# A change to a kernel

A Trainium2 kernel in raw Bass. Each change is traced through the code before it is run; then its result is given, and at the end why.

## The inputs

From the reference program:

~~~python
kernel_name = 'mk_perceiver_d1_seqx_r4_5c6122'
~~~

The reference program's inputs, by name, type and shape:

~~~text
x: float32 [8, 64, 256]
ctx_1024: float32 [8, 1601, 256]
L0_xattn_Wq: float32 [256, 256]
L0_xattn_bq: float32 [256]
L0_xattn_Wk: float32 [256, 256]
L0_xattn_bk: float32 [256]
L0_xattn_Wv: float32 [256, 256]
L0_xattn_bv: float32 [256]
L0_xattn_Wo: float32 [256, 256]
L0_xattn_bo: float32 [256]
L0_attn_key: float32 [4, 512, 256]
L0_attn_value: float32 [4, 512, 256]
L0_attn_in_proj_weight: float32 [768, 256]
L0_attn_out_proj_weight: float32 [256, 256]
L0_ffn_Wg: float32 [256, 8]
L0_ffn_bg: float32 [8]
L0_ffn_W1: float32 [8, 256, 1024]
L0_ffn_b1: float32 [8, 1024]
L0_ffn_W2: float32 [8, 1024, 256]
L0_ffn_b2: float32 [8, 256]
~~~

## The kernel

This version passes the check below. Parts that the changes do not touch are left out, as marked.

~~~python
from contextlib import ExitStack
import concourse.bass as bass
from concourse import mybir
F32 = mybir.dt.float32
F32R = mybir.dt.float32r
BF16 = mybir.dt.bfloat16
ACT = mybir.ActivationFunctionType
ALU = mybir.AluOpType
AX = mybir.AxisListType
P = 128
B, Q, D = 8, 64, 256
S = 1601
H, DK = 16, 16
DC = D // P
HG = P // DK
G = H // HG
PAIRS = HG // 2
TOK = B * Q
TT = TOK // P
KT = -(-S // P)
ROWS = [min(P, S - P * k) for k in range(KT)]
CW = 402
CH = [0, 400, 800, S - CW]
NC = len(CH)
EDGE = [0] + [c + CW for c in CH]
ROW_TILES = 2
RT = P // ROW_TILES
RH = HG // ROW_TILES
E, HID = 8, 1024
HC = HID // P
EPS = 1e-5
SCALE = 0.25
FAR = -1e30
STEPS = 2 * KT
CONST_DMAS, LATE_DMAS = 2, 7
CONSTS_MADE = 3
RING_BANKS = range(2, 7)
LATE_BANKS = range(4, 7)
SUM_PIECES = 4
K_UNITS = G * NC
PIECES = 4
PIECE = DC * HID // PIECES
K_AT = {k: [k] for k in range(K_UNITS)}
V_AT = {3: [0, 1]} | {k: [k - 2] for k in range(4, KT)}
def in_order(counts):
    return {k: range(sum(n for j, n in counts.items() if j < k), sum(n for j, n in counts.items() if j <= k))
            for k in counts}
M_PAIRS = K_UNITS * PAIRS // ROW_TILES
M_AT = in_order({1: 2, 2: 2, 3: 2, 4: 1, 5: 2, 6: 2, 7: 1, 8: 2, 9: 2})
SPLIT_AT = {2: (1, 3), 6: (2, 0), 8: (2, 1), 11: (2, 2)}
FIRST_ORDER = [
# ... lines 52 to 59 left out
    [("M", 12), ("M", 13), ("V", 5), ("V", 6), ("M", 14), ("M", 15)],
    [("V", 7), ("V", 8), ("V", 9), ("X", 0), ("X", 1), ("V", 10)],
]
FIRST_STEPS = len(FIRST_ORDER)
FIRST_SPLIT = {1: [(0, 1)], 2: [(0, 2)], 4: [(0, 3)], 9: [(1, 0)]}
FIRST_V_SPLIT_AT = 2
SPLIT_BY_POOL = [(0, 2), (0, 3)]
WARM_UP = (6, 8)
FIRST_TILE_SPLIT = {0: (1, 1), 1: (1, 2)}
REST_STATS_AT = 0
REST_CHAIN = {3: ["p1"], 5: ["r1"], 6: ["p2"], 8: ["r2"], 9: ["p3"], 11: ["r3"], 13: ["bias"]}
SHIFT_AT = KT - 1
FIND_SHIFT_AT = KT - 3
OWN_V = {0: 11, 1: 12}
LAST_V_AT = 1
CHAIN_AT = {3: ["y1"], 5: ["xt1"], 6: ["qk", "v"], 8: ["s0"], 10: ["st00", "st01"], 12: ["s1"], 13: ["st10", "st11"],
            15: ["o0"], 16: ["o1"], 18: ["y2"], 20: ["xt2"], 21: ["router"], 24: ["gt"], 25: ["b2"]}
CHAIN_AT_LAST = {2: ["y1"], 4: ["xt1"], 5: ["qk", "v"], 7: ["s0"], 8: ["st00", "st01"], 10: ["s1"],
                 11: ["st10", "st11"], 12: ["o0", "o1"], 14: ["y2"], 16: ["xt2"], 17: ["router"], 19: ["gt"],
                 20: ["b2"]}
CHAIN_ALONE = {1: ["y1"], 2: ["xt1"], 3: ["qk"], 5: ["s0", "s1", "v"], 6: ["st00", "st01"], 7: ["st10", "st11"],
               8: ["o0", "o1"], 9: ["y2"], 11: ["xt2"], 12: ["router"], 15: ["gt"], 16: ["b2"]}
ALONE_BANKS = [6, 2, 7, 3]
DONE_TILES = TT - 1
FIRST_HIDDEN = {0: [0, 1], 1: [2], 3: [3, 4], 9: [5, 6], 11: [7]}
FIRST_SPLIT_H = {0: [0, 1], 2: [2], 6: [3], 7: [4], 10: [5], 11: [6], 12: [7]}
FIRST_OUTPUT = {1: [0], 2: [1], 8: [2, 3, 4], 11: [5], 12: [6, 7]}
SECOND_HI_AT, SECOND_LO_AT = 4, 7
EXP_FROM, EXP_TO = 5, (7, 12)
LAST_ROWS_AT = 13
SPLIT_W_AT = [5, 6, 7, 8, 9, 10, 11, 12]
def both_tiles(pairs):
    return [("M", ROW_TILES * u + r) for u in pairs for r in range(ROW_TILES)]
READ_BY_ACT = {"p1", "p2", "p3", "v", "V", "VL", "X", "xt1", "qk", "st00", "st01", "st10", "st11", "xt2", "router", "gt"}
class Units:
    def __init__(self, before, batch_after, chain, own=True, after_shift=len(V_AT[SHIFT_AT]), banks=RING_BANKS,
                 late_banks=None):
        chain = chain or {}
        self.chain = chain
        self.after_shift = after_shift
        self.before = before
        self.at = {}
        self.ahead = {}
# ... lines 103 to 112 left out
        self.bank = [late_banks[n % len(late_banks)] if late_banks and n >= self.early else banks[n % len(banks)]
                     for n in range(len(order))]
    def counts(self, n):
        a = sum(self.by_act[:n])
        return n, a, n - a
    def bank_of(self, n):
        return self.bank[n]
    def total(self):
        return self.counts(len(self.by_act))
    def wait_filled(self, eng, sem, n):
        eng.wait_ge(sem, self.before[0] + n + 1)
    def wait_read_act(self, eng, by_act, kind):
        n = next(n for s in range(STEPS) for n, k, _ in self.at[s] if k == kind)
        eng.wait_ge(by_act, self.before[1] + self.counts(n + 1)[1])
    def wait_shift(self, eng, by_act, bi):
        if bi == 0:
            eng.wait_ge(by_act, self.before[1] - self.after_shift)
        else:
            n = max(n for s in range(KT) for n, kind, _ in self.at[s] if kind == "X")
            eng.wait_ge(by_act, self.before[1] + self.counts(n + 1)[1])
    def wait_keys(self, eng, by_dve, bi):
        if bi == 0:
            eng.wait_ge(by_dve, self.before[2])
        else:
            n = max(n for s in range(KT) for n, kind, _ in self.at[s] if kind == "K")
            eng.wait_ge(by_dve, self.before[2] + self.counts(n + 1)[2])
    def wait_free(self, eng, by_act, by_dve, n):
        same = [m for m in range(n) if self.bank[m] == self.bank[n]]
        if not same:
            if n == 0 and not (isinstance(self.before[1], int) and self.before[1] == 0):
                eng.wait_ge(by_act, self.before[1])
                eng.wait_ge(by_dve, self.before[2])
            return
        a, d = self.counts(same[-1] + 1)[1:]
        if self.by_act[same[-1]]:
            eng.wait_ge(by_act, self.before[1] + a)
        else:
            eng.wait_ge(by_dve, self.before[2] + d)
    def wait_early(self, eng, by_act, by_dve):
        a, d = self.counts(self.early)[1:]
        eng.wait_ge(by_act, self.before[1] + a)
        eng.wait_ge(by_dve, self.before[2] + d)
def alternate(a, b):
    row = []
    while a or b:
        row += a[:1] + b[:1]
        a, b = a[1:], b[1:]
    return row
def step_units(k, own, following, chain):
    m = both_tiles(M_AT.get(k, [])) if following else []
    if following and k == SHIFT_AT:
        m = [("X", g) for g in range(G)]
    others = [("K", u) for u in K_AT.get(k, [])] if following else []
    others += [(c, 0) for c in chain]
    row = m + others
    ahead = len(m[:ROW_TILES])
    row += [("VL", OWN_V[k])] if own and k in OWN_V else []
    row += [("V", u) for u in V_AT.get(k, [])] if following else []
    return ahead, row
def unit_of_max(u):
    c, rest = divmod(u, G * PAIRS)
    g, rest = divmod(rest, PAIRS)
    i, r = divmod(rest, ROW_TILES)
    width = EDGE[c + 1] - EDGE[c]
    return c, g, r * (PAIRS // ROW_TILES) + i, width + width % 2
def add(a, b, times=1):
    return tuple(x + times * y for x, y in zip(a, b))
# ... lines 180 to 187 left out
    prologue.bank = [RING_BANKS[n % len(RING_BANKS)] for n in range(len(order))]
# ... lines 189 to 191 left out
    def middle(t):
        return Units(add(start, middle_total, t - 1), 2, CHAIN_AT)
# ... lines 194 to 196 left out
PROLOGUE, FIRST, MIDDLE, LAST, TAIL = runs()
def perceiver_kernel(nc, x, ctx_t, w_t, wg_t, biases, bo_row, bg_row, w1, b1, w2, b2, eye, masks, causal, out):
    stack = ExitStack()
    with stack:
        def sem(name):
            return stack.enter_context(nc.semaphore(name))
        def sb(name, shape, dt=F32, where=stack):
            return where.enter_context(nc.sbuf_tensor(name, shape, dt))
# ... lines 205 to 253 left out
        earlier = sb("earlier", [P, E, E])
# ... lines 255 to 295 left out
        bank = stack.enter_context(nc.psum_tensor("bank", [P, 8, 512], F32))
        O = 7
# ... lines 298 to 323 left out
        filled = sem("filled")
        read_act = sem("read_act")
        read_dve = sem("read_dve")
# ... lines 327 to 329 left out
        exp_done = sem("exp_done")
# ... lines 331 to 342 left out
        xn2_split = sem("xn2_split")
        negmax_ready = sem("negmax_ready")
        gates_ready = sem("gates_ready")
        tile_done = sem("tile_done")
        w_in = [sem(f"w_in{i}") for i in range(2)]
        w_hi_done = sem("w_hi_done")
        w_split = sem("w_split")
        h_psum = sem("h_psum")
        h_ready = sem("h_ready")
        h_split = sem("h_split")
        y_chunk = sem("y_chunk")
        y_taken = sem("y_taken")
        y_bank = sem("y_bank")
        stored = sem("stored")
        block = stack.enter_context(nc.Block())
        def chunk_of_all(e, c):
            return (e + 1) * HC + c
        def score_bank(b, k):
            return ROW_TILES * (k % 2) if isinstance(b, int) and b == B - 1 else 0
        def is_first(b):
            return isinstance(b, int) and b == 0
        def split_lo(engine, eng, b, c):
            eng.wait_ge(ctx_hi_done, b * NC + c + 1)
            engine.tensor_tensor(ctx_lo[:, :, EDGE[c]:EDGE[c + 1]], ctx_raw[:, c % 2, :, 0:EDGE[c + 1] - EDGE[c]],
                                 ctx_hi[:, :, EDGE[c]:EDGE[c + 1]].bitcast(F32),
                                 ALU.subtract).then_inc(ctx_lo_done, 1)
        def sum_probabilities(engine, eng, b, k, s, pieces):
            n = b * KT + k
            eng.wait_ge(exp_done, n + 1)
            if k == 0 and not is_first(b):
                eng.wait_ge(denom_done, b)
            if k > 0:
                eng.wait_ge(summed, n)
            for i in range(pieces):
                cols = slice(i * G * 512 // pieces, (i + 1) * G * 512 // pieces)
                acc = prob_sum[0:ROWS[k], cols] if k else zero[:, 0:1].broadcast_to([P, G * 512 // pieces])
                ins = engine.tensor_tensor(prob_sum[0:ROWS[k], cols], probs[0:ROWS[k], s % 2, cols], acc[0:ROWS[k]],
                                           ALU.add)
            ins.then_inc(summed, 1)
        @block.sync
        def _(sp):
            sp.dma_start(x_all[:, 0:1, :], x[:, 0:1, :]).then_inc(x_in, 16)
            def load(b, c):
                if not (is_first(b) and c < 2):
                    sp.wait_ge(ctx_lo_done, b * NC + c - 1)
                sp.dma_start(ctx_raw[:, c % 2, :, 0:EDGE[c + 1] - EDGE[c]],
                             ctx_t[b, :, :, EDGE[c]:EDGE[c + 1]]).then_inc(ctx_in[c % 2], 16)
            def load_expert(e, i):
                sp.dma_start(raw_sb[i][:, 0], w1[e]).then_inc(w_in[i], 16)
                sp.dma_start(raw_sb[i][:, 1], w2[e]).then_inc(w_in[i], 16)
# ... lines 393 to 408 left out
            with sp.Fori(1, TT) as t:
                for bi in range(2):
                    for c in range(NC):
                        load(2 * t + bi, c)
            sp.wait_ge(scores_done, (B - 1) * KT + LAST_V_AT + 2)
            load_expert(0, 0)
            load_expert(1, 1)
            with sp.Fori(1, E // 2) as p:
                for i in range(2):
                    sp.wait_ge(w_split, (2 * p + i - 1) * 2 * PIECES)
                    load_expert(2 * p + i, i)
            for t in range(TT):
# ... lines 421 to 424 left out
        def _(pool):
# ... lines 426 to 431 left out
            def inverse_root(n, first=0, width=1):
                pool.wait_ge(stats_ready, n)
                at = slice(first, first + width)
                nc.gpsimd.tensor_tensor(rstd[:, at], var_eps[:, at], neg_half[:, at],
                                        ALU.pow).then_inc(rstd_ready, 1)
# ... lines 437 to 445 left out
            pool.wait_ge(rstd_ready, 1)
            def tile(t, more, chain):
                for s in range(STEPS):
                    bi, k = divmod(s, KT)
                    b = 2 * t + bi
                    if not more == bi == 1:
                        sum_probabilities(nc.gpsimd, pool, b, k, s, SUM_PIECES)
                    if t == 0 and s == REST_STATS_AT:
                        inverse_root(2, 1, TT - 1)
                    if "y1" in chain.get(s, []):
                        inverse_root(2 * t + 1)
                    if "y2" in chain.get(s, []):
                        inverse_root(2 * t + 2)
# ... lines 459 to 465 left out
        def _(act):
            def split_hi(b, c):
                act.wait_ge(ctx_in[c % 2], 16 * (2 * b + c // 2 + 1))
                nc.scalar.activation(ctx_hi[:, :, EDGE[c]:EDGE[c + 1]], ctx_raw[:, c % 2, :, 0:EDGE[c + 1] - EDGE[c]],
                                     ACT.Copy).then_inc(ctx_hi_done, 1)
            def queries_hi(src, t):
                for g in range(G):
                    nc.scalar.activation(q_hi[:, 2 * t:2 * t + 2, g, :],
                                         src[:, g * P:g * P + P].rearrange("p (b q) -> p b q", b=2),
                                         ACT.Identity, bias=bias_sb[:, 0, g:g + 1]).then_inc(q_hi_done, 1)
            def unit(units, n, kind, u, t, b, parity):
                if kind[0] == "r" and kind != "router":
                    units.wait_filled(act, filled, n)
                    queries_hi(bank[:, units.bank_of(n), :], int(kind[1]))
                    return
                if kind in ("M", "bias", "y1", "s0", "s1", "o0", "o1", "y2", "b2"):
                    return
                src = bank[:, units.bank_of(n), :]
                units.wait_filled(act, filled, n)
                if kind == "K":
                    c, g = divmod(u, G)
                    nc.scalar.activation(k_hi[parity][:, g, EDGE[c]:EDGE[c + 1]], src[:, EDGE[c] - CH[c]:CW],
                                         ACT.Identity, bias=bias_sb[:, 1, g:g + 1]).then_inc(k_hi_done, 1)
                elif kind in ("V", "VL"):
                    nc.scalar.activation(v_sb[0:ROWS[u], u * D:u * D + D], src[0:ROWS[u], 0:D],
                                         ACT.Copy).then_inc(read_act, 1)
                elif kind == "X":
                    nc.scalar.activation(shift_rows[:, parity, u, :], src, ACT.Copy,
                                         scale=1.0 / RT).then_inc(read_act, 1)
                elif kind == "xt1" or kind[0] == "p":
                    nc.scalar.activation(xn_t[:, :, :].rearrange("p c n -> p (c n)"), src[:, 0:D],
                                         ACT.Copy).then_inc(read_act, 1)
                elif kind == "qk":
                    nc.scalar.activation(k2_t[:, :, :], src[:, G * P:2 * G * P].rearrange("p (g n) -> p g n", g=G),
                                         ACT.Copy)
                    nc.scalar.activation(q2_t[:, :, :], src[:, 0:G * P].rearrange("p (g n) -> p g n", g=G),
                                         ACT.Copy, scale=SCALE).then_inc(read_act, 1)
                elif kind == "v":
                    nc.scalar.activation(v2[:, :], src[:, 0:D], ACT.Copy).then_inc(read_act, 1)
                elif kind.startswith("st"):
                    bi, g = int(kind[2]), int(kind[3])
                    rows = slice(bi * Q, bi * Q + Q)
                    nc.scalar.activation(probs2[rows, g * 512:g * 512 + 512], src[rows, :], ACT.Exp)\
                        .then_inc(read_act, 1)
                elif kind == "xt2":
                    nc.scalar.activation(xn_t[:, :, :].rearrange("p c n -> p (c n)"), src[:, 0:D],
                                         ACT.Copy).then_inc(read_act, 1)
                    act.wait_ge(read_act, units.before[1] + units.counts(n + 1)[1])
                    nc.scalar.activation(xn2_hi[:, :, bass.ds(t * P, P)], xn_t[:, :, :], ACT.Copy)\
                        .then_inc(xn2_hi_done, 1)
                elif kind == "router":
                    act.wait_ge(negmax_ready, t + 1)
                    nc.scalar.activation(logits[:, :], src[:, 0:E], ACT.Exp, bias=row_max[:, :],
                                         accum_out=row_sum[:, :]).then_inc(read_act, 1)
                elif kind == "gt":
                    nc.scalar.activation(gates_t[:, :], src[0:E, 0:P], ACT.Copy).then_inc(read_act, 1)
            def step(units, s, t, b, parity):
                for n, kind, u in units.at[s]:
                    if not (kind == "X" and units is not PROLOGUE):
                        unit(units, n, kind, u, t, b, parity)
            def prepare(k):
                for b, c in FIRST_SPLIT.get(k, []):
                    split_hi(b, c)
                if k == FIRST_V_SPLIT_AT:
                    act.wait_ge(v_weights_in, 16)
                    weights_hi(1, wv_hi)
                step(PROLOGUE, k, 0, 0, 0)
            def weights_hi(w, dst):
                nc.scalar.activation(dst[:, :, :], w_raw[:, w], ACT.Copy).then_inc(weights_hi_done, 1)
# ... lines 535 to 548 left out
            def split_w(i, count, j):
                w, part = divmod(j, PIECES)
                if j == 0:
                    act.wait_ge(w_in[i], count)
                at = slice(part * PIECE, part * PIECE + PIECE)
                nc.scalar.activation(w_hi[i][:, w, at], raw_sb[i][:, w, at], ACT.Copy).then_inc(w_hi_done, 1)
            def gelu(e, c, n, at, width, wait):
                act.wait_ge(h_psum, n + 1)
                if wait:
                    act.wait_ge(h_split, n - 1)
                nc.scalar.activation(h_raw[:, c % 2, 0:width], bank[:, at, 0:width],
                                     ACT.Gelu, bias=b1_sb[:, bass.ds(e, 1), c:c + 1].rearrange("p a b -> p (a b)"))\
                    .then_inc(h_ready, 1)
            def tile(t, units, more):
                for s in range(STEPS):
                    bi, k = divmod(s, KT)
                    b = 2 * t + bi
                    n = b * KT + k
                    if k == SHIFT_AT:
                        for m, kind, u in units.at[s][:units.ahead[s]]:
                            unit(units, m, kind, u, t - 1, b + 1, (bi + 1) % 2)
                    act.wait_ge(scores_done, n + 1)
                    if not (is_first(b) and k < 2):
                        act.wait_ge(pv_done, n - 1)
                        act.wait_ge(summed, n - 1)
                    nc.scalar.activation(probs[0:ROWS[k], s % 2, :].rearrange("p (g n) -> p g n", g=G),
                                         bank[0:ROWS[k], score_bank(b, k):score_bank(b, k) + ROW_TILES, :], ACT.Exp,
                                         scale=SCALE).then_inc(exp_done, 1)
                    step(units, s, t - 1, b + 1, (bi + 1) % 2)
                    if more == bi == 1 and k in SPLIT_W_AT:
                        split_w(0, 32, SPLIT_W_AT.index(k))
                    if k in SPLIT_AT and (more == 2 or more > bi and SPLIT_AT[k][0] == 1):
                        split_hi(b + SPLIT_AT[k][0], SPLIT_AT[k][1])
                    if is_first(b) and k in FIRST_TILE_SPLIT:
                        split_hi(*FIRST_TILE_SPLIT[k])
            tile(0, FIRST, 2)
            for t in range(1, TT - 1):
                tile(t, MIDDLE(t), 2)
            tile(TT - 1, LAST, 1)
            act.wait_ge(late_in, LATE_DMAS * 16)
            def alone(s):
                for m, kind, u in TAIL.at[s]:
                    unit(TAIL, m, kind, u, TT - 1, B, 0)
            def use_table(function):
                nc.scalar.activation(warm[:, :], zero[:, :], function)
            use_table(ACT.Gelu)
            for s in range(LAST_ROWS_AT):
                if s == EXP_FROM:
                    use_table(ACT.Exp)
                alone(s)
                if s in EXP_TO:
                    use_table(ACT.Gelu)
                for c in FIRST_HIDDEN.get(s, []):
                    gelu(0, c, c, c % 2, DONE_TILES * P, c >= 2)
                if s == SECOND_HI_AT:
                    for j in range(PIECES):
                        split_w(1, 32, j)
            def last_rows():
                for c in range(HC):
                    alone(LAST_ROWS_AT + c)
                    gelu(0, c, chunk_of_all(0, c), c % 3, P, True)
                    if c < PIECES:
                        split_w(1, 32, PIECES + c)
            def experts(p, more):
                for i in range(2):
                    e = 2 * p + i
# ... lines 615 to 630 left out
        def _(dve):
            links = [0, 0]
            def link(ins):
                links[0] += 1
                ins.then_inc(dve_step, 1)
                dve.wait_ge(dve_step, links[1] + links[0])
            def statistics(src, at=0):
                link(nc.vector.bn_stats(stats[:, at, :], src))
                nc.vector.memset(unused[:, :], 0.0)
                link(nc.vector.bn_aggr(mean_var[:, at, :], stats[:, at, :]))
            def normalize(dst, src, n, done, at=0):
                dve.wait_ge(rstd_ready, n)
                nc.vector.tensor_scalar(dst, src, mean_var[:, at, 0:1], rstd[:, at:at + 1], ALU.subtract,
                                        ALU.mult).then_inc(done, 1)
            def own_heads(src, read, count):
                both = src.rearrange("p (w s q) -> p w s q", w=2 * G, s=2)
                link(nc.vector.tensor_scalar(odd, both[:, :, 1, :], mask_sb[:, HG + 1:HG + 2], None, ALU.mult))
                nc.vector.scalar_tensor_tensor(out=own, in0=both[:, :, 0, :], scalar=mask_sb[:, HG:HG + 1],
                                               in1=odd, op0=ALU.mult, op1=ALU.add).then_inc(read, 1)
                dve.wait_ge(read, count)
            def divide_heads(dst, done):
                link(nc.vector.reciprocal(own[:, G:2 * G, :], own[:, G:2 * G, :]))
                nc.vector.tensor_tensor(dst, own[:, 0:G, :], own[:, G:2 * G, :], ALU.mult).then_inc(done, 1)
            def on_diagonal(dst, values, done):
                nc.vector.tensor_tensor(dst, ident[:, :].unsqueeze(1).broadcast_to([P, G * PAIRS, P]),
                                        values.unsqueeze(2).broadcast_to([P, G * PAIRS, P]), ALU.mult).then_inc(done, 1)
            def spread_own_queries(bi, dst):
                nc.vector.tensor_tensor(
                    dst[:, :, :, :], q2_t[:, :, bi * Q:bi * Q + Q].unsqueeze(2).broadcast_to([P, G, HG, Q]),
                    mask_sb[:, 0:HG].unsqueeze(1).unsqueeze(3).broadcast_to([P, G, HG, Q]),
                    ALU.mult).then_inc(qbd2_ready, 1)
            def spread_queries(b, parity, which=None):
                mask = row_mask[:, :].unsqueeze(1).unsqueeze(3).broadcast_to([P, G, RH, Q])
                for part, dst, done in ((q_hi, qbd_hi, qbd_hi_ready), (q_lo, qbd_lo, qbd_ready)):
                    if which and dst is not which:
                        continue
                    values = part[:, bass.ds(b, 1)].rearrange("p b g q -> p (b g) q").bitcast(F32)
                    nc.vector.tensor_tensor(dst[:, parity], values.unsqueeze(2).broadcast_to([P, G, RH, Q]),
                                            mask, ALU.mult).then_inc(done, 1)
            def queries_lo(src, t, done):
                dve.wait_ge(q_hi_done, G * t + G)
                for g in range(G):
                    nc.vector.scalar_tensor_tensor(
                        out=q_lo[:, 2 * t:2 * t + 2, g, :], in0=src[:, g * P:g * P + P].rearrange("p (b q) -> p b q", b=2),
                        scalar=bias_sb[:, 0, g:g + 1], in1=q_hi[:, 2 * t:2 * t + 2, g, :].bitcast(F32), op0=ALU.add,
                        op1=ALU.subtract).then_inc(q_split if g < G - 1 else done, 1)
            bias_added = FIRST.before[2] + FIRST.counts(1 + next(n for s in range(STEPS) for n, kind, _ in FIRST.at[s]
                                                                 if kind == "bias"))[2]
            def unit(units, n, kind, u, t, b, parity):
                src = bank[:, units.bank_of(n), :]
                if kind[0] == "r" and kind != "router":
                    queries_lo(src, int(kind[1]), read_dve)
                    return
                if kind == "K":
                    c, g = divmod(u, G)
                    dve.wait_ge(k_hi_done, b * K_UNITS + u + 1)
                    nc.vector.scalar_tensor_tensor(
                        out=k_lo[parity][:, g, EDGE[c]:EDGE[c + 1]], in0=src[:, EDGE[c] - CH[c]:CW],
                        scalar=bias_sb[:, 1, g:g + 1], in1=k_hi[parity][:, g, EDGE[c]:EDGE[c + 1]].bitcast(F32),
                        op0=ALU.add, op1=ALU.subtract).then_inc(read_dve, 1)
                elif kind == "router":
                    units.wait_filled(dve, filled, n)
                    nc.vector.tensor_reduce(row_max[:, :], src[:, 0:E], AX.X, ALU.max, negate=True)\
                        .then_inc(negmax_ready, 1)
                elif kind == "xt2":
                    dve.wait_ge(xn2_hi_done, t + 1)
                    nc.vector.tensor_tensor(xn2_lo[:, :, bass.ds(t * P, P)], xn_t[:, :, :],
                                            xn2_hi[:, :, bass.ds(t * P, P)].bitcast(F32), ALU.subtract)\
                        .then_inc(xn2_split, 1)
                if kind in READ_BY_ACT or kind == "K":
                    return
                units.wait_filled(dve, filled, n)
                if kind == "M":
                    c, g, j, width = unit_of_max(u)
                    nc.vector.tensor_reduce(maxes[:, g * PAIRS + j, c:c + 1], src[:, 0:width], AX.X,
                                            ALU.max).then_inc(read_dve, 1)
                elif kind == "bias":
                    dve.wait_ge(xn_ready, TT)
                    nc.vector.tensor_tensor(x_all[:, :, :], x_all[:, :, :],
                                            src[:, 0:D].unsqueeze(1).broadcast_to([P, TT, D]), ALU.add)\
                        .then_inc(read_dve, 1)
                elif kind in ("y1", "y2"):
                    if kind == "y1":
                        dve.wait_ge(read_dve, bias_added)
                    x_tile = x_all[:, bass.ds(t, 1), :].rearrange("p a n -> p (a n)")
                    nc.vector.tensor_tensor(x1[:, :], src[:, 0:D], x_tile if kind == "y1" else x1[:, :],
                                            ALU.add).then_inc(read_dve, 1)
                elif kind in ("s0", "s1"):
                    nc.vector.tensor_tensor(masked[:, :, :], src.rearrange("p (n k) -> p n k", k=Q),
                                            causal_sb[:, :].unsqueeze(1).broadcast_to([P, G * PAIRS, Q]),
                                            ALU.add).then_inc(read_dve, 1)
                elif kind in ("o0", "o1"):
                    bi = int(kind[1])
                    own_heads(src, read_dve, units.before[2] + units.counts(n + 1)[2])
                    divide_heads(o2_t[:, :, bi * Q:bi * Q + Q], o2_ready)
                elif kind == "b2":
                    x_tile = x_all[:, bass.ds(t, 1), :].rearrange("p a n -> p (a n)")
                    nc.vector.tensor_tensor(x_tile, x1[:, :], src[:, 0:D], ALU.add).then_inc(read_dve, 1)
                    nc.vector.memset(unused[:, :], 0.0).then_inc(tile_done, 1)
            def after_units(units, s, *kinds):
                for n, kind, _ in units.at[s]:
                    if kinds and kind not in kinds:
                        continue
                    if kind in ("y1", "y2", "s0", "s1"):
                        dve.wait_ge(read_dve, units.before[2] + units.counts(n + 1)[2])
                    if kind in ("y1", "y2"):
                        statistics(x1[:, :])
# ... lines 738 to 743 left out
            def route(units, t):
                units.wait_read_act(dve, read_act, "router")
                link(nc.vector.reciprocal(row_sum[:, :], row_sum[:, :]))
                link(nc.vector.tensor_scalar(logits[:, :], logits[:, :], row_sum[:, :], None, ALU.mult))
# ... lines 748 to 758 left out
            def chain_between(units, s, t):
# ... lines 760 to 764 left out
                if "qk" in before:
                    units.wait_read_act(dve, read_act, "qk")
                    spread_own_queries(0, qbd2)
                    if units is TAIL:
                        spread_own_queries(1, qbd2_alone)
                if "st01" in before and units is not TAIL:
                    units.wait_read_act(dve, read_act, "st01")
                    spread_own_queries(1, qbd2)
                if "router" in before:
                    route(units, t)
            def variances(first, last):
                for t in range(first, last):
                    statistics(x_all[:, t, :], t)
                nc.vector.tensor_scalar(var_eps[:, first:last], mean_var[:, first:last, 1], EPS, None,
                                        ALU.add).then_inc(stats_ready, 1)
# ... lines 780 to 782 left out
            def find_shift():
                link(nc.vector.tensor_reduce(neg_max[:, :], maxes[:, :, :], AX.X, ALU.max, negate=True))
                on_diagonal(shift[:, :, :], neg_max[:, :], shift_ready)
            def prepare(k):
                if k == FIRST_STEPS - 1:
                    dve.wait_ge(read_dve, PROLOGUE.total()[2])
                    find_shift()
                    queries_lo(bank[:, 1, :], 0, q_split)
                    dve.wait_ge(q_split, G)
                    spread_queries(0, 0, qbd_lo)
                for b, c in FIRST_SPLIT.get(k, []):
                    if (b, c) not in SPLIT_BY_POOL:
                        split_lo(nc.vector, dve, b, c)
                for n, kind, u in PROLOGUE.at[k]:
                    unit(PROLOGUE, n, kind, u, 0, 0, 0)
# ... lines 798 to 810 left out
            nc.vector.tensor_copy(ident_bf[:, :], ident[:, :])
            link(nc.vector.memset(earlier[:, :, :], 0.0))
            for e in range(1, E):
                nc.vector.memset(earlier[:, e, 0:e], 1.0)
            dve.wait_ge(bo_psum, 1)
            link(nc.vector.tensor_tensor(bo_all[:, :], bank[0:1, O, 0:D], bo_sb[:, :], ALU.add))
            def split_w(i, n, j):
                w, part = divmod(j, PIECES)
                at = slice(part * PIECE, part * PIECE + PIECE)
                dve.wait_ge(w_hi_done, n + 1)
                nc.vector.tensor_tensor(w_lo[i][:, w, at], raw_sb[i][:, w, at], w_hi[i][:, w, at].bitcast(F32),
                                        ALU.subtract).then_inc(w_split, 1)
            last_rest = max(n for s in range(KT) for n, kind, _ in FIRST.at[s] if kind[0] == "r")
            rest_queries_read = FIRST.before[2] + FIRST.counts(last_rest + 1)[2]
            def tile(t, units, more, chain):
                for s in range(STEPS):
                    bi, k = divmod(s, KT)
                    b = 2 * t + bi
                    if more == bi == 1:
                        sum_probabilities(nc.vector, dve, b, k, s, 1)
                    if k == 0 and more > bi:
                        if not is_first(b):
                            dve.wait_ge(scores_done, b * KT)
                            dve.wait_ge(q_split, G + TT - 1)
                            dve.wait_ge(read_dve, rest_queries_read)
                        spread_queries(b + 1, (bi + 1) % 2)
                    if k == 1 and not is_first(b):
                        dve.wait_ge(denom_done, b)
                        at = (bi + 1) % 2 * Q
                        own_heads(bank[:, O, :], o_read, b)
                    if k == FIND_SHIFT_AT and more > bi:
                        n = max(n for j in range(s) for n, kind, _ in units.at[j] if kind == "M")
                        dve.wait_ge(read_dve, units.before[2] + units.counts(n + 1)[2])
                        find_shift()
                    for m, kind, u in units.at[s]:
                        unit(units, m, kind, u, t - 1, b + 1, (bi + 1) % 2)
                    if k == 1 and not is_first(b):
                        divide_heads(o_t[:, :, at:at + Q], o_ready)
                    after_units(units, s)
                    if chain:
                        chain_between(units, s, t - 1)
                    if t == 0 and s == REST_STATS_AT:
                        dve.wait_ge(rest_in, 16)
                        variances(1, TT)
                    for kind in units.chain.get(s + 1, []):
                        if kind[0] == "p":
                            tile_of = int(kind[1])
                            if tile_of > 1:
                                n = next(n for j in range(s) for n, kind, _ in units.at[j] if kind == f"p{tile_of - 1}")
                                units.wait_filled(dve, filled, n)
                            normalize(xn[:, :], x_all[:, tile_of, :], 2, xn_ready, tile_of)
                    if is_first(b) and k in FIRST_TILE_SPLIT:
                        split_lo(nc.vector, dve, *FIRST_TILE_SPLIT[k])
                    if k - 1 in SPLIT_AT and (more == 2 or more > bi and SPLIT_AT[k - 1][0] == 1):
                        split_lo(nc.vector, dve, b + SPLIT_AT[k - 1][0], SPLIT_AT[k - 1][1])
                    if more == bi == 1 and k in SPLIT_W_AT:
                        split_w(0, SPLIT_W_AT.index(k), SPLIT_W_AT.index(k))
            tile(0, FIRST, 2, False)
            for t in range(1, TT - 1):
                tile(t, MIDDLE(t), 2, True)
            tile(TT - 1, LAST, 1, True)
            dve.wait_ge(denom_done, B)
            own_heads(bank[:, O, :], o_read, B)
            divide_heads(o_t[:, :, Q:2 * Q], o_ready)
            def gated_sum(e, first, last, at):
                for t in range(first, last):
                    ins = nc.vector.scalar_tensor_tensor(
                        out=x_all[:, t, :], in0=bank[:, at + t // 2, (t % 2) * D:(t % 2) * D + D],
                        scalar=gates[:, t, bass.ds(e, 1)], in1=x_all[:, t, :], op0=ALU.mult, op1=ALU.add)
                ins.then_inc(y_taken, 1)
            def split_h(c, n, width, wait):
                dve.wait_ge(h_ready, n + 1)
                if wait:
                    dve.wait_ge(y_chunk, n - 3)
                link(nc.vector.tensor_copy(h_hi[:, c % 4, 0:width], h_raw[:, c % 2, 0:width]))
                nc.vector.tensor_tensor(h_lo[:, c % 4, 0:width], h_raw[:, c % 2, 0:width],
                                        h_hi[:, c % 4, 0:width].bitcast(F32), ALU.subtract).then_inc(h_split, 1)
            def alone(s):
                for m, kind, u in TAIL.at[s]:
                    unit(TAIL, m, kind, u, TT - 1, B, 0)
                    if kind == "s0":
                        after_units(TAIL, s, "s0")
                after_units(TAIL, s, "y1", "y2", "s1")
                chain_between(TAIL, s, TT - 1)
# ... lines 895 to 901 left out
            def last_rows():
                for c in range(HC):
                    alone(LAST_ROWS_AT + c)
                    split_h(c, chunk_of_all(0, c), P, True)
                    if c < PIECES:
                        split_w(1, 3 * PIECES + c, PIECES + c)
            def experts(p, more):
                for i in range(2):
                    e = 2 * p + i
# ... lines 911 to 935 left out
        def _(pe):
            def split_product(dst, pairs, start=True, stop=True, **more):
                n = 0
                for (a_hi, a_lo), (b_hi, b_lo) in pairs:
                    for lhs, rhs in ((a_hi, b_hi), (a_hi, b_lo), (a_lo, b_hi)):
                        n += 1
                        last = nc.tensor.matmul(dst, lhs, rhs, start=(start and n == 1),
                                                stop=(stop and n == 3 * len(pairs)), **more)
                return last
            def weigh_heads(dst_bank, at, lhs, p_rows, start, stop, place):
                for g in range(G):
                    for j in range(PAIRS):
                        m = place(g, j)
                        ins = nc.tensor.matmul(dst_bank[32 * j:32 * j + 32, (at + g) * P:(at + g + 1) * P], lhs(g, j),
                                               p_rows[:, m * P:(m + 1) * P],
                                               start=(start and g == 0), stop=stop, skip_group_check=True)
                return ins
            def by_group(g, j):
                return g * PAIRS + j
            def by_row_tile(g, j):
                r, i = divmod(j, PAIRS // ROW_TILES)
                return (r * G + g) * (PAIRS // ROW_TILES) + i
            def transposes(dst):
                for c in range(DC):
                    ins = nc.tensor.transpose(dst[:, c * P:c * P + P], xn[:, c * P:c * P + P], ident[:, :])
                return ins
            def own_queries_of(dst):
                for g in range(G):
                    for c in range(DC):
                        ins = nc.tensor.matmul(dst[:, g * P:g * P + P], w_sb[:, 0, c, g * P:g * P + P], xn_t[:, c, :],
                                               start=(c == 0), stop=(c == DC - 1))
                return ins
            def unit(units, n, kind, u, t, b, parity):
# ... lines 969 to 1078 left out
                elif kind == "b2":
                    units.wait_read_act(pe, read_act, "gt")
                    ins = nc.tensor.matmul(dst[:, 0:D], gates_t[:, :], b2_sb[:, :], start=True, stop=True)
                ins.then_inc(filled, 1)
            def shift_scores(units, b, bi, k):
                n = b * KT + k
                rows = ROWS[k]
                if units is LAST and bi == 1 and k >= 1:
                    if k == 1:
                        units.wait_early(pe, read_act, read_dve)
                    pe.wait_ge(exp_done, n - 1)
                elif not (is_first(b) and k == 0):
                    pe.wait_ge(exp_done, n)
                if k == 0:
                    pe.wait_ge(qbd_ready, b + 1)
                    units.wait_shift(pe, read_act, bi)
                    units.wait_keys(pe, read_dve, bi)
                for r in range(ROW_TILES):
                    at = slice(RT * r, RT * r + RT)
# ... lines 1098 to 1100 left out
            def scores(b, bi, k):
                rows = ROWS[k]
                keys = slice(k * P, k * P + rows)
                for g in range(G):
                    for part in range(3):
                        for r in range(ROW_TILES):
                            at = slice(RT * r, RT * r + RT)
                            stays = (k_hi, k_hi, k_lo)[part][bi][at, g, keys]
                            moves = (qbd_hi, qbd_lo, qbd_hi)[part][at, bi, g].rearrange("p h q -> p (h q)")
                            ins = nc.tensor.matmul(bank[0:rows, score_bank(b, k) + r, g * RH * Q:(g + 1) * RH * Q], stays, moves,
                                                   start=False, stop=(part == 2), skip_group_check=True)
                ins.then_inc(scores_done, 1)
            def weigh(b, bi, k):
                n = b * KT + k
                buf = (KT * bi + k) % 2
                pe.wait_ge(exp_done, n + 1)
                if k == 0 and not is_first(b):
                    pe.wait_ge(o_read, b)
                rows = slice(0, ROWS[k])
                weigh_heads(bank[:, O, :], 0, lambda g, j: v_sb[rows, k * D + g * P + 32 * j:k * D + g * P + 32 * j + 32],
                            probs[rows, buf, :], k == 0, k == KT - 1, by_row_tile).then_inc(pv_done, 1)
            def denominators(b):
                pe.wait_ge(summed, (b + 1) * KT)
                weigh_heads(bank[:, O, :], G, lambda g, j: ones_f[:, 0:32], prob_sum[:, :], False, True,
                            by_row_tile).then_inc(denom_done, 1)
            def prepare(k):
                for n, kind, u in PROLOGUE.at[k]:
                    unit(PROLOGUE, n, kind, u, 0, 0, 0)
            def warm_up(count):
                for _ in range(count):
                    nc.tensor.matmul(bank[:, O, :], ones_bf[:, :], ones_bf[:, :].unsqueeze(1).broadcast_to([P, 4, P]),
                                     start=True, stop=True)
# ... lines 1133 to 1151 left out
            def tile(t, units):
                for s in range(STEPS):
                    bi, k = divmod(s, KT)
                    b = 2 * t + bi
                    if k == 2:
                        weigh(b, bi, 0)
                    if k != SHIFT_AT:
                        shift_scores(units, b, bi, k)
                    for n, kind, u in units.at[s][:units.ahead[s]]:
                        unit(units, n, kind, u, t - 1, b + 1, (bi + 1) % 2)
                    if k == SHIFT_AT:
                        shift_scores(units, b, bi, k)
                    scores(b, bi, k)
                    if k == 1 and not is_first(b):
                        denominators(b - 1)
                    for n, kind, u in units.at[s][units.ahead[s]:]:
                        unit(units, n, kind, u, t - 1, b + 1, (bi + 1) % 2)
                    if k == 0 and not is_first(b):
                        weigh(b - 1, (bi + 1) % 2, KT - 1)
                    if k >= 2:
                        weigh(b, bi, k - 1)
            tile(0, FIRST)
            for t in range(1, TT - 1):
                tile(t, MIDDLE(t))
            tile(TT - 1, LAST)
            weigh(B - 1, 1, KT - 1)
            denominators(B - 1)
            def hidden(i, c, at, first, last):
                w = [part[i][:, 0, :].rearrange("p (d n) -> p d n", d=DC) for part in (w_hi, w_lo)]
                cols, toks = slice(c * P, c * P + P), slice(first * P, last * P)
                split_product(bank[:, at, 0:(last - first) * P],
                              [((w[0][:, d, cols], w[1][:, d, cols]), (xn2_hi[:, d, toks], xn2_lo[:, d, toks]))
                               for d in range(DC)]).then_inc(h_psum, 1)
            def output(i, c, n, at, first, last, by_bank=False):
                pe.wait_ge(h_split, n + 1)
                cols = slice(c * D, c * D + D)
                for t in range(first, last):
                    toks = slice((t - first) * P, (t - first) * P + P)
                    ins = split_product(bank[:, at + t // 2, (t % 2) * D:(t % 2) * D + D],
                                        [((h_hi[:, c % 4, toks], h_lo[:, c % 4, toks]),
                                          (w_hi[i][:, 1, cols], w_lo[i][:, 1, cols]))],
                                        start=(c == 0 and (t % 2 == 0 or t == first)), stop=(c == HC - 1), skip_group_check=True)
                    if by_bank and t % 2:
                        ins.then_inc(y_bank, 1)
                if not by_bank:
                    ins.then_inc(y_chunk, 1)
            def alone(s):
                for n, kind, u in TAIL.at[s]:
                    unit(TAIL, n, kind, u, TT - 1, B, 0)
            for s in range(LAST_ROWS_AT):
                alone(s)
                for c in FIRST_HIDDEN.get(s, []):
                    if c == 0:
                        pe.wait_ge(w_split, PIECES)
                        pe.wait_ge(xn2_split, DONE_TILES)
                    if c >= 2:
                        pe.wait_ge(h_ready, c - 1)
                    hidden(0, c, c % 2, 0, DONE_TILES)
                for c in FIRST_OUTPUT.get(s, []):
                    if c == 0:
                        pe.wait_ge(w_split, 2 * PIECES)
                    output(0, c, c, 4, 0, DONE_TILES)
            def last_rows():
                pe.wait_ge(xn2_split, TT)
                for c in range(HC):
                    n = chunk_of_all(0, c)
                    alone(LAST_ROWS_AT + c)
                    pe.wait_ge(h_ready, n - 1 if c < 2 else n - 2)
                    hidden(0, c, c % 3, DONE_TILES, TT)
                    if c >= 2:
                        output(0, c - 2, n - 2, 4, DONE_TILES, TT)
            def experts(p):
                for i in range(2):
                    e = 2 * p + i
                    if is_first(e):
                        last_rows()
                        continue
                    second = is_first(p)
                    for c in range(HC):
                        n = chunk_of_all(e, c)
                        if c == 0:
                            pe.wait_ge(w_split, e * 2 * PIECES + PIECES)
                        if c == 2 and second:
                            pe.wait_ge(tile_done, TT)
                        if second and c < 2:
                            alone(LAST_ROWS_AT + HC + c)
                        pe.wait_ge(h_ready, n - 1 if second and c < 2 else n - 3)
                        hidden(i, c, c % 4, 0, TT)
                        if c >= 2:
                            if c == 2:
                                pe.wait_ge(w_split, e * 2 * PIECES + 2 * PIECES)
                            if c == 2 and not second:
                                pe.wait_ge(y_taken, e - 1)
# ... lines 1245 to 1253 left out
def kernel(**a):
# ... lines 1255 to 1257 left out
    def t(w):
        w = np.asarray(w)
        return w.T.reshape(DC, P, -1).transpose(1, 0, 2)
# ... lines 1261 to 1269 left out
    hidden = np.where(np.arange(Q)[None] > (row % Q)[:, None], np.float32(FAR), np.float32(0))
# ... lines 1271 to 1282 left out
    for name, v in arrays.items():
        v = np.ascontiguousarray(v)
        feeds["in_" + name] = v
        args.append(nc.dram_tensor("in_" + name, v.shape, mybir.dt.from_np(v.dtype), kind="ExternalInput").ap())
    out = nc.dram_tensor("result", (P, TT, D), F32, kind="ExternalOutput").ap()
# ... lines 1288 to 1291 left out
~~~

## The check

Each version is built for the chip and then run in the instruction-level simulator with its race detector on. The run must end, and the outputs must be finite and agree with the reference within bounds. A version can fail by a data race, a semaphore race, a deadlock, NaN or inf, wrong values, a read of memory that it has not written, or a refusal by the build. The simulator fills memory that was never written with NaN and refuses most reads of bytes that still belong to an earlier tile. The race detector takes semaphore waits and drains, with what follows from them, as order. Queue order serves between TensorE's matmuls and transposes, except in the row-tile case below; on another engine it does not order a compute instruction's write after an earlier compute instruction's read, whatever the distance. It also counts as data races, when nothing orders them, two engines on one PSUM bank and 32-partition quadrant, reads included; two matmuls from different row tiles of one tiling mode into one bank and quadrant; and two Pool instructions in which different Q7 cores both read or both write the same 16 partitions, the cores being counted from each operand's start partition. A wait on an engine's compute instruction covers its earlier compute instructions. Most reads of SBUF or PSUM bytes last written under another tensor's name are refused, padding included.

## Change 1, to the kernel above

~~~diff
--- before.py
+++ after.py
@@ -75,13 +75,13 @@
 CHAIN_AT = {3: ["y1"], 5: ["xt1"], 6: ["qk", "v"], 8: ["s0"], 10: ["st00", "st01"], 12: ["s1"], 13: ["st10", "st11"],
             15: ["o0"], 16: ["o1"], 18: ["y2"], 20: ["xt2"], 21: ["router"], 24: ["gt"], 25: ["b2"]}
 CHAIN_AT_LAST = {2: ["y1"], 4: ["xt1"], 5: ["qk", "v"], 7: ["s0"], 8: ["st00", "st01"], 10: ["s1"],
-                 11: ["st10", "st11"], 12: ["o0", "o1"], 14: ["y2"], 16: ["xt2"], 17: ["router"], 19: ["gt"],
-                 20: ["b2"]}
+                 11: ["st10", "st11"], 12: ["o0", "o1"], 15: ["y2"], 17: ["xt2"], 18: ["router"], 22: ["gt"],
+                 23: ["b2"]}
 CHAIN_ALONE = {1: ["y1"], 2: ["xt1"], 3: ["qk"], 5: ["s0", "s1", "v"], 6: ["st00", "st01"], 7: ["st10", "st11"],
                8: ["o0", "o1"], 9: ["y2"], 11: ["xt2"], 12: ["router"], 15: ["gt"], 16: ["b2"]}
 ALONE_BANKS = [6, 2, 7, 3]
 DONE_TILES = TT - 1
-FIRST_HIDDEN = {0: [0, 1], 1: [2], 3: [3, 4], 9: [5, 6], 11: [7]}
+FIRST_HIDDEN = {1: [2], 3: [3, 4], 9: [5, 6], 11: [7]}
 FIRST_SPLIT_H = {0: [0, 1], 2: [2], 6: [3], 7: [4], 10: [5], 11: [6], 12: [7]}
 FIRST_OUTPUT = {1: [0], 2: [1], 8: [2, 3, 4], 11: [5], 12: [6, 7]}
 SECOND_HI_AT, SECOND_LO_AT = 4, 7
@@ -358,7 +358,7 @@
         def chunk_of_all(e, c):
             return (e + 1) * HC + c
         def score_bank(b, k):
-            return ROW_TILES * (k % 2) if isinstance(b, int) and b == B - 1 else 0
+            return ROW_TILES * ((k + 1) % 2) if b == B - 1 else 0
         def is_first(b):
             return isinstance(b, int) and b == 0
         def split_lo(engine, eng, b, c):
@@ -592,6 +592,8 @@
             def use_table(function):
                 nc.scalar.activation(warm[:, :], zero[:, :], function)
             use_table(ACT.Gelu)
+            for c in range(2):
+                gelu(0, c, c, c, DONE_TILES * P, False)
             for s in range(LAST_ROWS_AT):
                 if s == EXP_FROM:
                     use_table(ACT.Exp)
@@ -826,8 +828,6 @@
                 for s in range(STEPS):
                     bi, k = divmod(s, KT)
                     b = 2 * t + bi
-                    if more == bi == 1:
-                        sum_probabilities(nc.vector, dve, b, k, s, 1)
                     if k == 0 and more > bi:
                         if not is_first(b):
                             dve.wait_ge(scores_done, b * KT)
@@ -838,6 +838,8 @@
                         dve.wait_ge(denom_done, b)
                         at = (bi + 1) % 2 * Q
                         own_heads(bank[:, O, :], o_read, b)
+                    if more == bi == 1 and k > 0:
+                        sum_probabilities(nc.vector, dve, b, k - 1, s - 1, 1)
                     if k == FIND_SHIFT_AT and more > bi:
                         n = max(n for j in range(s) for n, kind, _ in units.at[j] if kind == "M")
                         dve.wait_ge(read_dve, units.before[2] + units.counts(n + 1)[2])
@@ -865,6 +867,8 @@
                         split_lo(nc.vector, dve, b + SPLIT_AT[k - 1][0], SPLIT_AT[k - 1][1])
                     if more == bi == 1 and k in SPLIT_W_AT:
                         split_w(0, SPLIT_W_AT.index(k), SPLIT_W_AT.index(k))
+                    if more == bi == 1 and k == KT - 1:
+                        sum_probabilities(nc.vector, dve, b, k, s, 1)
             tile(0, FIRST, 2, False)
             for t in range(1, TT - 1):
                 tile(t, MIDDLE(t), 2, True)
@@ -1174,8 +1178,6 @@
             for t in range(1, TT - 1):
                 tile(t, MIDDLE(t))
             tile(TT - 1, LAST)
-            weigh(B - 1, 1, KT - 1)
-            denominators(B - 1)
             def hidden(i, c, at, first, last):
                 w = [part[i][:, 0, :].rearrange("p (d n) -> p d n", d=DC) for part in (w_hi, w_lo)]
                 cols, toks = slice(c * P, c * P + P), slice(first * P, last * P)
@@ -1198,12 +1200,16 @@
             def alone(s):
                 for n, kind, u in TAIL.at[s]:
                     unit(TAIL, n, kind, u, TT - 1, B, 0)
+            pe.wait_ge(w_split, PIECES)
+            pe.wait_ge(xn2_split, DONE_TILES)
+            pe.wait_ge(exp_done, B * KT - 1)
+            hidden(0, 0, 0, 0, DONE_TILES)
+            weigh(B - 1, 1, KT - 1)
+            hidden(0, 1, 1, 0, DONE_TILES)
+            denominators(B - 1)
             for s in range(LAST_ROWS_AT):
                 alone(s)
                 for c in FIRST_HIDDEN.get(s, []):
-                    if c == 0:
-                        pe.wait_ge(w_split, PIECES)
-                        pe.wait_ge(xn2_split, DONE_TILES)
                     if c >= 2:
                         pe.wait_ge(h_ready, c - 1)
                     hidden(0, c, c % 2, 0, DONE_TILES)
~~~

### Trace

1. The diff, hunk by hunk.
- `CHAIN_AT_LAST`: y2, xt2, router, gt and b2 move to steps 15, 17, 18, 22 and 23.
- `FIRST_HIDDEN` loses its step 0 chunks (0 and 1).
- `score_bank`: for batch 7, even k goes to banks 2 and 3, odd k to banks 0 and 1. The `isinstance` test goes.
- ScalarE: gelu of chunks 0 and 1 is issued before the step loop, reading banks 0 and 1.
- VectorE: the sum of probabilities for batch 7 lags one step, with the last at the end of k = 12.
- TensorE: the last weigh and the denominators move behind the new hidden(0) and around hidden(1). New waits are on `w_split`, `xn2_split` and `exp_done`; two old ones go.

2. Constants. S = 1601 gives KT = 13 and STEPS = 26; the last block has 65 rows. TT = 4, B = 8, G = 2, HG = 8, PAIRS = 4. `LAST` is t = 3: steps 0 to 12 are batch 6, steps 13 to 25 are batch 7. Every tile that calls `score_bank` uses a Python integer t, so dropping `isinstance` is harmless.

3. New end of the score sequence: is bank 0 free for `hidden(0, 0, 0, 0, DONE_TILES)`? Block k = 12 of batch 7 is now in banks 2 and 3; k = 11 (n = 102) was in 0 and 1. The line `pe.wait_ge(exp_done, B * KT - 1)` waits for 103, which is the exp of n = 102. Banks 0 and 1 are free. The weigh that follows waits for `exp_done` 104, so banks 2 and 3 are also read before `TAIL` takes bank 2 for xt1.

4. Does hidden(0) wait for something that needs it? `w_split` 4 comes from VectorE's `split_w` at k = 5 to 8 of batch 7. `xn2_split` 3 comes from xt2 of tile 2, now at step 17. Neither needs the last weigh. ScalarE reaches the new gelu only after the exp of n = 103, and `h_psum` 1 and 2 come from the two hiddens. `h_raw` has two slots, c % 2, so chunks 0 and 1 need no `h_split` wait. No cycle here.

5. The lagged sum. At VectorE step k the sum of k - 1 waits for `exp_done` 91 + k, and the exp of block k waits for `summed` 90 + k, that is, sums through block k - 2. That sum is at VectorE step k - 1, ahead of that step's units.
- First trip: step 14 runs `own_heads` after `denom_done` 7, then sums block 0. The exp of k = 2 needs `summed` 92, which is that sum. `denominators(6)` is issued at TensorE step 14 and needs `summed` 91, from Pool's batch 6.
- Middle trip: the exp of k = 6 needs 96, given by the sum of block 4 at step 18.
- Last trip: step 25 sums blocks 11 and 12, reaching 104, which `denominators(7)` awaits.

The buffer stays the right one, because `s - 1` goes with `k - 1`. The printed waits close this without a cycle.

6. The start of batch 7. Block k = 0 formerly wrote banks 0 and 1 and now writes `score_bank(7, 0)` = 2 * (1 % 2) = 2, so banks 2 and 3. These belong to `RING_BANKS = range(2, 7)`. In the kernel before, their first score use was k = 1, and exactly there stands
`if k == 1: units.wait_early(pe, read_act, read_dve)`.
The diff leaves that line alone. Does anything else at k = 0 wait for ring units in banks 2 and 3?

7. Who held those banks last? Counting `LAST` units by `step_units`, steps 0 to 11: 2, 6, 6, 7, 5, 8, 6, 5, 7, 5, 2, 3, total 62. Maxima check: 16 pairs make 32 M units, as `M_PAIRS` says. Step 12 adds X0 (62), X1 (63), o0 (64), o1 (65), V10 (66). With `banks[n % 5]`: X0 bank 4, X1 bank 5, o0 bank 6, o1 bank 2, V10 bank 3. Five consecutive ring units use all five banks, so some step 12 unit holds bank 2 and another bank 3 whatever the offset. The definition of `early` is partly left out (`__init__`). The count assumes that late banks begin no sooner than step 13, which fits a `wait_early` at step 14.

8. TensorE at step 13, before it writes: `pe.wait_ge(exp_done, n)` with n = 91, the exp of batch 6's k = 12; `qbd_ready` 8, signalled around step 0; `wait_shift` for bi = 1, covering `read_act` up to X1; `wait_keys`, covering `read_dve` up to the last K unit, at step 7. The three omitted lines in `shift_scores` sit inside the row-tile loop and are not guessed at. `scores(7, 1, 0)` itself is printed, writes `bank[0:rows, score_bank(b, k) + r, ...]`, and has no wait.

9. Does any of these cover the two reads?
- o1 in bank 2 is read by VectorE's `own_heads(src, read_dve, ...)`. Its `read_dve` count is beyond the last K count. The exp waits only for scores, `pv_done` and `summed`; batch 6's sums are Pool's. Nothing awaits the o1 read.
- V10 in bank 3 is read by ScalarE in `step(...)`, after the exp of n = 90 on that queue. `exp_done` 91 therefore precedes it, and its `read_act` count lies beyond X1.

There are no `ahead` units in step 13, so no `wait_free` comes in between either. Queue order on TensorE orders the filling of these banks, not their reads by other engines.

10. Consequence. The step 13 score matmuls can write banks 2 and 3 while VectorE reads o1 and ScalarE reads V10. The Trainium skill (PSUM page) says that TensorE writing a bank and quadrant while VectorE or ScalarE accesses it is a collision the hardware does not arbitrate. Here it is also a plain overwrite of data not yet read.

11. Remaining places. For k = 1, banks 0 and 1: the wait is `exp_done` 91, which covers batch 6's k = 12 there; for k = 2, 92 covers k = 0. The two-bank alternation holds after the start. Moving y2 to 15 and later keeps the chain order, and these steps stay within 25; parts of the chain code are left out. New operands are the same matmul, ACTIVATE and add forms as before, so no legality question arises.

12. Weighing. The end of the flip is well guarded, by `exp_done` 103. The start is not: banks 2 and 3 are taken one step sooner than the `wait_early` that frees them. The forecast is a data race on PSUM banks 2 and 3 at batch 7, k = 0, against the reads of o1 and V10. The remaining doubt is the unseen definition of `early`, should it move step 12's units to banks 4 to 6.

Verdict before the run: it fails with a data race (chance of passing: 12 in 100).

### Result

The version failed with a data race.

~~~text
PsumBankConflict: PSUM bank conflict (core 0): Activation READ(bank) and the earlier PE WRITE(bank) both use PSUM bank 3, partitions 0-31, and nothing orders them: the earlier instruction is PE instruction #3603 and engine Activation is only synchronized with PE instructions through #3589.
Prior Instruction I-8622 :  PE Matmult out=[dt.float32@bank_set+1536:[[4096, 128], [1, 256]]] in=[dt.float32r@qbd_lo_set+66048:[[1024, 64], [1, 256]], dt.float32r@k_hi1_set+204928:[[3202, 64], [1, 128]]] start_tensor_calc=False stop_tensor_calc=False tile_size=(64, 128) tile_position=(64, 0) 
Current Instruction I-1667 : ACT Activation wait:S[filled]>=491 out=[dt.float32@v_sb_set+2560:[[3328, 128], [1, 256]]] in=[dt.float32@bank_set+1536:[[4096, 128], [1, 256]], 0, 1, 0] func=ActivationFunctionType.Copy  update:S[read_act]++1
~~~

## Trying a fix

Steps 6 to 9 of the trace found this fault. The message shows V10: `v_sb_set+2560` is 10 * D, and `bank_set+1536` is bank 3. The earlier PE matmul is batch 7's first score block. Before it, TensorE must await every read of the units of steps 0 to 12.

~~~diff
--- before.py
+++ after.py
@@ -149,4 +149,9 @@
         else:
             eng.wait_ge(by_dve, self.before[2] + d)
+    def wait_before(self, eng, by_act, by_dve, step):
+        n = max(n for s in range(step) for n, _, _ in self.at[s])
+        a, d = self.counts(n + 1)[1:]
+        eng.wait_ge(by_act, self.before[1] + a)
+        eng.wait_ge(by_dve, self.before[2] + d)
     def wait_early(self, eng, by_act, by_dve):
         a, d = self.counts(self.early)[1:]
@@ -1098,4 +1103,6 @@
                     units.wait_shift(pe, read_act, bi)
                     units.wait_keys(pe, read_dve, bi)
+                    if units is LAST and bi == 1:
+                        units.wait_before(pe, read_act, read_dve, KT)
                 for r in range(ROW_TILES):
                     at = slice(RT * r, RT * r + RT)
~~~

Both reads, V10 by ScalarE and o1 by VectorE, now precede the step 13 matmuls. They belong to step 12 and need nothing from TensorE's step 13, so no cycle arises. Counting only steps below `KT` leaves VL 11 out, which TensorE fills after these scores. The old `wait_early` stays for block 1. Remaining risk: left-out buffer aliases may make the first gelu, now ahead of the last weigh, a race that this fault hid. Chance of passing: 82 in 100.

The patched version passed the check.

The run confirms that the added waits order both step 12 reads before batch 7's first scores, and the check found no second fault behind them; it was not run on a chip. The patch cures the fault. `wait_before` adds no more than needed, since V10 and o1 are the last step 12 units of their readers. It gives up the overlap of the step 13 scores with those reads. The flip of `score_bank` and the early hiddens stay.

## Why change 1 failed

The rule is the check's: two engines on one PSUM bank and quadrant need an order. Before the change, k = 0 of batch 7 used banks 0 and 1, which lie outside `RING_BANKS`, and banks 2 and 3 came at k = 1 behind `wait_early`.

A chip could give wrong results: where the two accesses overlap in time, the Trainium skill (PSUM page) gives a collision error and wrong data, and the code lets scores overwrite V10 before it is read.

The trace in hindsight. Steps 6 to 9 decided it, and they hold.

Step 7 rested on the left-out `early` in `__init__`; the message settles it for V10, which was in bank 3. The same race on o1 in bank 2 follows from the code but is not named by the message. The patched version keeps the new bank order and awaits both reads before k = 0, by a count that does not use `early`. Step 3's placing of xt1 in bank 2 also rested on left-out lines; no message names it, and the patched version passed with that part unchanged.

To carry over. When the order of a two-bank alternation is flipped, check that the wait which frees each borrowed pair of PSUM banks still comes before its new first use, including reads by other engines that follow the awaited instruction on their queue.
